# A change to a kernel

A Trainium2 kernel in Tile for eight cores. Each change is traced through the code before it is run; then its result is given, and at the end why.

## The inputs

From the reference program:

~~~python
kernel_name = 'mk_audio_tower_d1_tok_audfeat512_r4_853c15'
~~~

The reference program's inputs, by name, type and shape, before any split over the cores:

~~~text
x: bfloat16 [8, 64, 1000]
L0_tok_W1: bfloat16 [202, 808]
L0_tok_b1: bfloat16 [808]
L0_tok_W2: bfloat16 [808, 128]
L0_tok_b2: bfloat16 [128]
L0_attn_A: bfloat16 [32, 32]
L0_attn_B: bfloat16 [32, 128]
L0_attn_C: bfloat16 [128, 32]
L0_attn_D: bfloat16 [128]
L0_attn_log_dt: bfloat16 [128]
L0_attn_W_out: bfloat16 [128, 128]
L0_attn_b_out: bfloat16 [128]
L0_ffn_Wuz: bfloat16 [256, 128]
L0_ffn_buz: bfloat16 [256]
L0_ffn_Wwz: bfloat16 [256, 256]
L0_ffn_bwz: bfloat16 [256]
L0_ffn_Wur: bfloat16 [256, 128]
L0_ffn_bur: bfloat16 [256]
L0_ffn_Wwr: bfloat16 [256, 256]
L0_ffn_bwr: bfloat16 [256]
L0_ffn_Wu: bfloat16 [256, 128]
L0_ffn_bu: bfloat16 [256]
L0_ffn_Ww: bfloat16 [256, 256]
L0_ffn_bw: bfloat16 [256]
L0_ffn_Wo: bfloat16 [128, 256]
L0_ffn_bo: bfloat16 [128]
~~~

## The kernel

This version passes the check below.

~~~python
import numpy as np
import ml_dtypes
import concourse.bass as bass
import concourse.tile as tile
from concourse import mybir
DT = mybir.dt
AF = mybir.ActivationFunctionType
OP = mybir.AluOpType
ET = mybir.EngineType
F32, F16, BF = DT.float32, DT.float16, DT.bfloat16
L = 320
CHUNKS = [(0, 16), (16, 32), (32, 64), (64, 128), (128, 192), (192, 256), (256, 320)]
NDBL = 19
PI = float(np.pi)
def input_shard_spec():
    return {"x": (("core_a", "core_b", "hbm"), None, None)}
def _dft_table():
    n = np.arange(200)[:, None].astype(np.float64)
    k = np.arange(101)[None, :].astype(np.float64)
    ph = 2 * np.pi * ((n * k) % 200) / 200
    c, s = np.cos(ph), -np.sin(ph)
    s[:, 0] = 0.0
    s[:, 100] = 0.0
    out = np.zeros((128, 2, 2, 2, 101), ml_dtypes.bfloat16)
    for i, m in enumerate((c, s)):
        hi = m.astype(ml_dtypes.bfloat16)
        lo = (m - hi.astype(np.float64)).astype(ml_dtypes.bfloat16)
        for j, w in enumerate((hi, lo)):
            out[:, 0, j, i] = w[:128]
            out[:72, 1, j, i] = w[128:]
    ident = np.eye(128, dtype=ml_dtypes.bfloat16)
    return np.concatenate([ident, out.reshape(128, -1)], axis=1)
def kernel(tc, ins, outs):
    nc = tc.nc
    from contextlib import ExitStack
    with ExitStack() as es:
        sb = es.enter_context(tc.sbuf_pool(name="sb", bufs=1))
        def T(shape, dt, name):
            return sb.tile(shape, dt, name=name)
        mm = nc.tensor.matmul
        V, A_, G = nc.vector, nc.scalar, nc.gpsimd
        table = nc.inline_tensor(_dft_table(), name="dfttab")
        tab = T([128, 128 + 808], BF, "tab")
        x_sb = T([128, 3, 256], BF, "x_sb")
        xr = ins["x"][:, :, :].flatten().rearrange("(t p) -> t p", p=200)
        ld = T([128, 128], BF, "ld")
        a_bf = T([32, 32], BF, "a_bf")
        b_bf = T([32, 128], BF, "b_bf")
        c_bf = T([128, 32], BF, "c_bf")
        d_bf = T([128, 1], BF, "d_bf")
        w1a = T([102, 808], BF, "w1a")
        w1b = T([101, 808], BF, "w1b")
        w2 = T([101, 8, 128], BF, "w2")
        b2bc = T([128, 128], BF, "b2bc")
        bobc = T([128, 128], BF, "bobc")
        wout = T([128, 128], BF, "wout")
        wn = {k: T([128, 2, 256], BF, "wn" + k) for k in "rzc"}
        un = {k: T([128, 2, 128], BF, "un" + k) for k in "rzc"}
        won = T([128, 256], BF, "won")
        biasL = T([128, 3, 256], BF, "biasL")
        boP = T([128, 128], BF, "boP")
        ab16, an16 = T([102, L], F16, "ab16"), T([101, L], F16, "an16")
        ones = T([128, 128], BF, "ones")
        nhalf = T([128, 1], F32, "nhalf")
        tiny = T([128, 1], F32, "tiny")
        G.memset(nhalf[:], -0.5)
        G.memset(tiny[:], 1e-30)
        G.memset(x_sb[:, :, 200:256], 0.0)
        G.memset(x_sb[64:128, 2, 0:200], 0.0)
        G.memset(ab16[96:102, :], 1.0 / 32)
        G.memset(boP[:], 0.0)
        G.memset(biasL[:], 0.0)
        G.memset(ones[:], 1.0)
        suf = {"r": "r", "z": "z", "c": ""}
        sp, ac = nc.sync, nc.scalar
        sp.dma_start(out=ld[:], in_=ins["L0_attn_log_dt"][:].partition_broadcast(128))
        ac.dma_start(out=tab[:], in_=table[:, :])
        sp.dma_start(out=x_sb[:, 0, 0:200], in_=xr[0:128, :])
        sp.dma_start(out=a_bf[:], in_=ins["L0_attn_A"][:, :])
        sp.dma_start(out=x_sb[:, 1, 0:200], in_=xr[128:256, :])
        sp.dma_start(out=x_sb[:64, 2, 0:200], in_=xr[256:320, :])
        ac.dma_start(out=w1b[:], in_=ins["L0_tok_W1"][101:202, :])
        sp.dma_start(out=w1a[0:101, :], in_=ins["L0_tok_W1"][0:101, :])
        sp.dma_start(out=w1a[101:102, :], in_=ins["L0_tok_b1"][:].unsqueeze(0))
        sp.dma_start(out=w2[:], in_=ins["L0_tok_W2"][:, :].rearrange("(c p) d -> p c d", p=101))
        sp.dma_start(out=b2bc[:], in_=ins["L0_tok_b2"][:].partition_broadcast(128))
        sp.dma_start(out=b_bf[:], in_=ins["L0_attn_B"][:, :])
        sp.dma_start(out=wout[:], in_=ins["L0_attn_W_out"][:, :])
        sp.dma_start(out=c_bf[:], in_=ins["L0_attn_C"][:, :])
        sp.dma_start(out=d_bf[:], in_=ins["L0_attn_D"][:].unsqueeze(1))
        sp.dma_start(out=bobc[:], in_=ins["L0_attn_b_out"][:].partition_broadcast(128))
        for k in "rzc":
            sp.dma_start(out=wn[k][:], in_=ins["L0_ffn_Ww" + suf[k]][:, :].rearrange("(h p) d -> p h d", p=128))
            sp.dma_start(out=un[k][:], in_=ins["L0_ffn_Wu" + suf[k]][:, :].rearrange("(h p) d -> p h d", p=128))
        for i, k in enumerate("rzc"):
            sp.dma_start(out=biasL[0:1, i, :], in_=ins["L0_ffn_bu" + suf[k]][:].unsqueeze(0))
            sp.dma_start(out=biasL[1:2, i, :], in_=ins["L0_ffn_bw" + suf[k]][:].unsqueeze(0))
        sp.dma_start(out=won[:], in_=ins["L0_ffn_Wo"][:, :])
        sp.dma_start(out=boP[0:1, :], in_=ins["L0_ffn_bo"][:].unsqueeze(0))
        idb = tab[:, 0:128]
        dft = tab[:, 128:].rearrange("p (k j i f) -> p k j i f", k=2, j=2, i=2)
        id16 = T([128, 128], F16, "id16")
        id32 = T([32, 32], F32, "id32")
        I2 = T([32, 32], F32, "I2")
        pro = ExitStack()
        pp = pro.enter_context(tc.psum_pool(name="pp", bufs=1))
        pR, pP, pX, pRE, pIM, pH0, pH1, pW = [pp.tile([128, 512], F32, name="q" + n) for n in ("R", "P", "X", "RE", "IM", "H0", "H1", "W")]
        e = T([128, 128], F32, "e")
        A_.activation(e[:], ld[:], AF.Exp)
        V.tensor_copy(id32[:], tab[:32, 0:32])
        V.tensor_scalar(I2[:], id32[:], 2.0, None, op0=OP.mult)
        V.tensor_scalar(e[:], e[:], 1e-4, 1.0, op0=OP.max, op1=OP.min)
        dts = T([128, 1], F32, "dts")
        V.reduce_sum(dts[:], e[:], axis=mybir.AxisListType.X)
        mh = T([128, 2], F32, "mh")
        V.tensor_scalar(mh[:, 0:1], dts[:], -0.5 / 128, None, op0=OP.mult)
        V.tensor_scalar(mh[:, 1:2], dts[:], 1.0 / 128, None, op0=OP.mult)
        M = T([32, 32], F32, "M")
        V.scalar_tensor_tensor(M[:], a_bf[:], mh[:32, 0:1], id32[:], op0=OP.mult, op1=OP.add)
        Msq = T([32, 32], F32, "Msq")
        V.tensor_tensor(Msq[:], M[:], M[:], op=OP.mult)
        ss = T([32, 1], F32, "ss")
        V.reduce_sum(ss[:], Msq[:], axis=mybir.AxisListType.X)
        Dr = T([32, 1], F32, "Dr")
        G.tensor_tensor(Dr[:], ss[:], nhalf[:32, :], op=OP.pow)
        Mq = T([32, 32], F32, "Mq")
        V.tensor_scalar(Mq[:], M[:], Dr[:, 0:1], None, op0=OP.mult)
        MqT = T([32, 32], F32, "MqT")
        V.transpose(MqT[:], Mq[:])
        Rm = [T([32, 32], F32, f"Rm{i}") for i in range(3)]
        Pm = [T([32, 32], F32, f"Pm{i}") for i in range(2)]
        qR, qP = pR[:32, 0:32], pP[:32, 0:32]
        mm(qR, MqT[:], MqT[:], start=True, stop=True)
        V.scalar_tensor_tensor(Rm[0][:], qR, -1.0 / 32, id32[:], op0=OP.mult, op1=OP.add)
        V.tensor_tensor(Pm[0][:], Rm[0][:], id32[:], op=OP.add)
        for k in range(NDBL):
            a, b = k % 3, (k + 1) % 3
            mm(qR, Rm[a][:], Rm[a][:], start=True, stop=True)
            V.tensor_copy(Rm[b][:], qR)
            mm(qP, Rm[b][:], Pm[k % 2][:], start=True, stop=True)
            V.tensor_tensor(Pm[1 - k % 2][:], qP, Pm[k % 2][:], op=OP.add)
        P = Pm[NDBL % 2]
        Xm = T([32, 32], F32, "Xm")
        XT = T([32, 32], F32, "XT")
        Zm = T([32, 32], F32, "Zm")
        mm(qR, Mq[:], P[:], start=True, stop=True)
        mm(qP, P[:], Mq[:], start=True, stop=True)
        V.tensor_scalar(Xm[:], qR, 1.0 / 32, None, op0=OP.mult)
        V.tensor_scalar(XT[:], qP, 1.0 / 32, None, op0=OP.mult)
        mm(qR, MqT[:], Xm[:], start=True, stop=True)
        V.tensor_tensor(Zm[:], I2[:], qR, op=OP.subtract)
        mm(qP, Zm[:], XT[:], start=True, stop=True)
        invT = T([32, 32], F32, "invT")
        V.tensor_scalar(invT[:], qP, Dr[:, 0:1], None, op0=OP.mult)
        AbT = T([128, 128], F16, "AbT")
        BbT = T([128, 128], F16, "BbT")
        G.memset(AbT[:], 0.0)
        G.memset(BbT[:], 0.0)
        b32 = T([32, 128], F32, "b32")
        G.tensor_copy(b32[:], b_bf[:])
        pB = pR[:, 64:96]
        mm(pB, b32[:], invT[:], start=True, stop=True)
        V.tensor_scalar(BbT[:, 0:32], pB, mh[:, 1:2], None, op0=OP.mult)
        V.scalar_tensor_tensor(AbT[:32, 0:32], invT[:], 2.0, id32[:], op0=OP.mult, op1=OP.subtract)
        xT = T([128, 2, 384], BF, "xT")
        xb = pX[:, :].bitcast(BF)
        x16 = pX[:, :].bitcast(F16)
        g16 = T([101, 8, L], F16, "g16")
        h = T([128, 3, 128], F32, "h")
        hb2 = T([128, 3, 128], F32, "hb2")
        x1 = T([128, 3, 128], F16, "x1")
        x1T = T([128, 384], F16, "x1T")
        nj = (128, 128, 64)
        def layernorm(dst, src, nm, eng=None):
            n = src.shape[0]
            p0 = src.base_partition() if callable(src.base_partition) else src.base_partition
            st = T([128, 6], F32, "st" + nm)
            ag = T([128, 2], F32, "ag" + nm)
            rs = T([128, 1], F32, "rs" + nm)
            ve = T([128, 1], F32, "ve" + nm)
            sl = slice(p0, p0 + n)
            ops = [
                lambda: V.bn_stats(st[sl, :], src),
                lambda: V.bn_aggr(ag[sl, :], st[sl, :]),
                lambda: V.tensor_scalar(ve[sl, :], ag[sl, 1:2], 1e-5, None, op0=OP.add),
                lambda: G.tensor_tensor(rs[sl, :], ve[sl, :], nhalf[sl, :], op=OP.pow),
                lambda: (eng or V).tensor_scalar(dst, src, ag[sl, 0:1], rs[sl, 0:1], op0=OP.subtract, op1=OP.mult),
            ]
            return ops
        slices = ((0, 128, (0,)), (128, L, (1, 2)))
        f = {}
        for q, (a, b, js) in enumerate(slices):
            for n in ("re2", "im2", "xa", "sx", "sy", "s", "r", "den", "rec", "w", "at", "iq", "m", "q0"):
                f[n, q] = T([101, b - a], F32, f"{n}_{q}")
        def front(q):
            a, b, js = slices[q]
            o = 0 if q == 0 else 256
            n = 128 * len(js)
            for kh in range(2):
                for i, j in enumerate(js):
                    nc.tensor.transpose(xb[:, o + kh * n + i * 128:o + kh * n + i * 128 + 128], x_sb[:, j, kh * 128:kh * 128 + 128], idb)
            A_.activation(xT[:, :, a:a + n], xb[:, o:o + 2 * n].rearrange("p (k c) -> p k c", k=2), AF.Copy)
            RE, IM = pRE[:101, a:b], pIM[:101, a:b]
            for i, dst in enumerate((RE, IM)):
                c = 0
                for kh in range(2):
                    for j in range(2):
                        mm(dst, dft[:, kh, j, i, :], xT[:, kh, a:b], start=(c == 0), stop=(c == 3))
                        c += 1
            A_.activation(f["re2", q][:], RE, AF.Square)
            A_.activation(f["im2", q][:], IM, AF.Square)
            G.tensor_tensor(f["s", q][:], f["re2", q][:], f["im2", q][:], op=OP.add)
            A_.activation(f["xa", q][:], RE, AF.Abs)
        def mid(q):
            a, b, js = slices[q]
            RE, IM = pRE[:101, a:b], pIM[:101, a:b]
            A_.activation(f["r", q][:], f["s", q][:], AF.Sqrt)
            V.scalar_tensor_tensor(f["den", q][:], f["r", q][:], 1e-30, f["xa", q][:], op0=OP.max, op1=OP.add)
            V.reciprocal(f["rec", q][:], f["den", q][:])
            A_.activation(ab16[0:101, a:b], f["r", q][:], AF.Copy, scale=1.0 / 32)
            A_.activation(f["sx", q][:], RE, AF.Sign, bias=tiny[:101, 0:1])
            A_.activation(f["sy", q][:], IM, AF.Sign, bias=tiny[:101, 0:1])
            V.tensor_tensor(f["iq", q][:], IM, f["sx", q][:], op=OP.mult)
            G.tensor_tensor(f["m", q][:], f["sy", q][:], f["sx", q][:], op=OP.mult)
            G.tensor_tensor(f["q0", q][:], f["sy", q][:], f["m", q][:], op=OP.subtract)
            V.tensor_tensor(f["w", q][:], f["iq", q][:], f["rec", q][:], op=OP.mult)
        def back(q):
            a, b, js = slices[q]
            A_.activation(f["at", q][:], f["w", q][:], AF.Arctan)
            V.scalar_tensor_tensor(an16[:, a:b], f["q0", q][:], PI / 4, f["at", q][:], op0=OP.mult, op1=OP.add)
            for m in range(8):
                pm = (pH0, pH1)[m % 2][:101, 0:b - a]
                mm(pm, w1a[:, m * 101:(m + 1) * 101], ab16[:, a:b], start=True, stop=False)
                mm(pm, w1b[:, m * 101:(m + 1) * 101], an16[:, a:b], start=False, stop=True)
                er = T([101, b - a], F32, f"er{q}{m}")
                A_.activation(er[:], pm, AF.Erf, scale=float(32 / np.sqrt(2)))
                V.scalar_tensor_tensor(g16[:, m, a:b], er[:], 1.0, pm, op0=OP.add, op1=OP.mult)
            for j in js:
                n = nj[j]
                ph = (pRE, pIM, pH0)[j][:n, 384:512] if j < 2 else pH0[:n, 0:128]
                for m in range(8):
                    mm(ph, g16[:, m, j * 128:j * 128 + n], w2[:, m, :], start=(m == 0), stop=(m == 7))
                V.scalar_tensor_tensor(h[:n, j, :], ph, 16.0, b2bc[:n, :], op0=OP.mult, op1=OP.add)
                for g in layernorm(x1[:n, j, :], h[:n, j, :], f"a{j}"):
                    g()
                G.tensor_tensor(hb2[:n, j, :], h[:n, j, :], bobc[:n, :], op=OP.add)
                nc.tensor.transpose(x16[:, j * 128:j * 128 + n], x1[:n, j, :], id16[:n, :n])
                A_.activation(x1T[:, j * 128:j * 128 + n], x16[:, j * 128:j * 128 + n], AF.Copy)
        front(0)
        V.tensor_scalar(w1b[:], w1b[:], 1.0 / 16, None, op0=OP.mult)
        front(1)
        mid(0)
        mid(1)
        G.tensor_copy(id16[:], idb)
        back(0)
        back(1)
        W = {}
        wb = pW[:, :].bitcast(BF)
        for k in "rzc":
            W[k] = T([128, 2, 256], BF, "W" + k)
            for ih in range(2):
                for oh in range(2):
                    nc.tensor.transpose(wb[:, ih * 256 + oh * 128:ih * 256 + oh * 128 + 128], wn[k][:, oh, ih * 128:(ih + 1) * 128], idb)
            A_.activation(W[k][:].rearrange("p a b -> p (a b)"), wb[:, 0:512], AF.Copy)
        UW = T([128, 3, 256], BF, "UW")
        for i, k in enumerate("rzc"):
            for oh in range(2):
                nc.tensor.transpose(wb[:, i * 256 + oh * 128:i * 256 + oh * 128 + 128], un[k][:, oh, :], idb)
        A_.activation(UW[:].rearrange("p a b -> p (a b)"), wb[:, 0:768], AF.Copy)
        WoT = T([128, 2, 128], BF, "WoT")
        wtT = T([128, 128], BF, "wtT")
        for kh in range(2):
            nc.tensor.transpose(wb[:, kh * 128:kh * 128 + 128], won[:, kh * 128:(kh + 1) * 128], idb)
        nc.tensor.transpose(wb[:, 256:384], wout[:], idb)
        A_.activation(WoT[:].rearrange("p a b -> p (a b)"), wb[:, 0:256], AF.Copy)
        A_.activation(wtT[:], wb[:, 256:384], AF.Copy)
        WDT = T([128, 128], F16, "WDT")
        d32 = T([128, 1], F32, "d32")
        V.tensor_copy(d32[:], d_bf[:])
        V.tensor_scalar(WDT[:], wtT[:], d32[:, 0:1], None, op0=OP.mult)
        WCT = T([128, 128], F16, "WCT")
        G.memset(WCT[:], 0.0)
        mm(pW[:32, 256:384], c_bf[:], wtT[:], start=True, stop=True)
        V.tensor_copy(WCT[:32, :], pW[:32, 256:384])
        for j in range(3):
            n = nj[j]
            mm(pW[:n, 384:512], x1T[:, j * 128:j * 128 + n], WDT[:], start=True, stop=True)
            V.tensor_tensor(hb2[:n, j, :], pW[:n, 384:512], hb2[:n, j, :], op=OP.add)
        pro.close()
        ps = es.enter_context(tc.psum_pool(name="ps", bufs=1))
        RR = ps.tile([128, 2, 512], F32, name="RR")
        CC = ps.tile([128, 2, 512], F32, name="CC")
        ZZ = ps.tile([128, 2, 512], F32, name="ZZ")
        U = ps.tile([128, 512], F32, name="U")
        X = ps.tile([128, 512], F32, name="X")
        PB = {k: (b[:, 0, :], b[:, 1, :]) for k, b in (("r", RR), ("c", CC), ("z", ZZ))}
        mm(U[:, 0:L], BbT[:], x1T[:, 0:L], start=True, stop=True)
        S = T([128, 384], F16, "S")
        G.memset(S[:], 0.0)
        hist = T([128, L + 1, 4], F32, "hist")
        V.memset(hist[:, 0, :], 0.0)
        hv = lambda t: hist[:, t, :].rearrange("p (m i) -> p m i", i=2)[:, :, 1]
        hs16 = T([128, 2, 384], F16, "hs16")
        G.memset(hs16[:], 0.0)
        WS = T([128, 2, 256], F16, "WS")
        two = lambda n, dt: [T([128, 2], dt, n + str(i)) for i in range(2)]
        z, rh = two("z", F32), two("rh", F16)
        four = lambda n: [T([128, 2, 2], F32, n + str(i)) for i in range(2)]
        om, cv = four("om"), four("cv")
        for t in om:
            G.memset(t[:], 0.0)
        flat = lambda x: x[:].rearrange("p m i -> p (m i)")
        c16 = two("c16", F16)
        vp = [T([128, 2, 2], F16, f"vp{i}") for i in range(2)]
        h1 = T([128, 3, 128], F32, "h1")
        x2 = [T([128, 128], F16, f"x2_{i}") for i in range(2)]
        for t in x2:
            G.memset(t[:], 0.0)
        x2T = [T([128, 64], F16, f"x2T_{i}") for i in range(2)]
        o32 = T([128, 128], F32, "o32")
        mine = T([128, 3, 128], BF, "mine")
        G.memset(mine[:], 0.0)
        started = set()
        def wmm(bank, col, w, kh, m, rhs):
            mm(bank[m][:, col:col + 1], w[:, kh, m * 128:(m + 1) * 128], rhs, start=False, stop=True, skip_group_check=True)
        def ssm_mm(k):
            if 0 < k < L:
                mm(U[:, k:k + 1], AbT[:], S[:, k - 1:k], start=False, stop=True, skip_group_check=True)
        def ssm_act(k):
            if k < L:
                A_.activation(S[:, k:k + 1], U[:, k:k + 1], AF.Tanh)
        def bulk(ci, which):
            t0, t1 = CHUNKS[ci]
            for i, k in enumerate("rzc"):
                if k not in which:
                    continue
                for m in range(2):
                    bk = PB[k][m]
                    st = (k, m) not in started
                    started.add((k, m))
                    mm(bk[:, t0:t1], UW[:, i, m * 128:(m + 1) * 128], x2T[ci % 2][:, 0:t1 - t0], start=st, stop=False, skip_group_check=True)
                    mm(bk[:, t0:t1], biasL[:, i, m * 128:(m + 1) * 128], ones[:, 0:t1 - t0], start=False, stop=True, skip_group_check=True)
        def post(ci):
            t0, t1 = CHUNKS[ci]
            j = t0 // 128
            p1 = t1 - j * 128
            p0 = 0 if t1 <= 32 else t0 - j * 128
            sl = slice(p0, p1)
            hh = h1[sl, j, :]
            xx = x2[ci % 2]
            ln = layernorm(xx[sl, :], hh, f"b{ci}", G)
            off = t0 - j * 128
            def a_mm():
                mm(X[:, 0:128], S[:, j * 128:(j + 1) * 128], WCT[:], start=True, stop=True)
            def a_add():
                V.tensor_tensor(hh, X[sl, 0:128], hb2[sl, j, :], op=OP.add)
            def tr():
                mm(X[:, 0:t1 - t0], xx[:], id16[:, off:off + t1 - t0], start=True, stop=True)
            def cp():
                A_.activation(x2T[ci % 2][:, 0:t1 - t0], X[:, 0:t1 - t0], AF.Copy)
            return [
                [("pe", a_mm), ("dve", a_add)],
                [("dve", ln[0])],
                [("dve", ln[1])],
                [("dve", ln[2])],
                [("pool", ln[3]), ("pool", ln[4])],
                [("pe", tr)],
                [("act", cp), ("pe", lambda: bulk(ci, "r"))],
                [("pe0", lambda: bulk(ci, "c")), ("pe", lambda: bulk(ci, "z"))],
            ]
        def outp(t0, t1):
            j = t0 // 128
            sl = slice(t0 - j * 128, t1 - j * 128)
            def cv():
                A_.activation(hs16[:, :, t0:t1], hist[:, t0 + 1:t1 + 1, :].rearrange("p t (m i) -> p m t i", i=2)[:, :, :, 1], AF.Copy)
            def om_():
                for kh in range(2):
                    mm(X[:, 0:128], hs16[:, kh, j * 128:(j + 1) * 128], WoT[:, kh, :], start=(kh == 0), stop=False)
                mm(X[:, 0:128], ones[:], boP[:], start=False, stop=True)
            def sg():
                A_.activation(o32[sl, :], X[sl, 0:128], AF.Sigmoid)
            def ad():
                G.tensor_tensor(mine[sl, j, :], o32[sl, :], h1[sl, j, :], op=OP.add)
            return [[("act", cv)], [("pe", om_)], [("act", sg)], [("pool", ad)]]
        sched = {}
        def place(start, items):
            for i, it in enumerate(items):
                for slot, f in it:
                    sched.setdefault((start + i, slot), []).append(f)
        def run(t, slot):
            for f in sched.get((t, slot), []):
                f()
        with tc.manual_schedule(engines={ET.PE, ET.Activation, ET.DVE, ET.Pool}):
            nssm = CHUNKS[0][1]
            for k in range(nssm):
                ssm_mm(k)
                ssm_act(k)
            for it in post(0):
                for s in ("act", "pe", "pe0", "dve", "dve0", "pool"):
                    for slot, f in it:
                        if slot == s:
                            f()
            cur = nssm
            ci = 1
            tnow = 0
            for ci in range(1, len(CHUNKS)):
                done = (CHUNKS[ci][1] - nssm + 1) // 2
                place(done, post(ci))
            for t0 in range(0, 256, 64):
                place(t0 + 66 if t0 + 66 + 4 <= L else L, outp(t0, t0 + 64))
            for t in range(L):
                a, b = t % 2, 1 - t % 2
                RP = slice(408 + 2 * a, 410 + 2 * a)
                if t > 0:
                    for kh in range(2):
                        for m in range(2):
                            wmm(PB["r"], t, WS, kh, m, c16[b][:, kh:kh + 1])
                    ssm_act(cur)
                    cur += 1
                    for kh in range(2):
                        V.tensor_tensor(vp[b][:, kh, 1:2], om[b][:, kh, 1:2], c16[b][:, kh:kh + 1], op=OP.mult)
                    V.tensor_tensor_scan(hist[:, t, :], flat(om[b]), flat(cv[b]), 0.0, op0=OP.mult, op1=OP.add)
                    for kh, m in ((0, 1), (1, 0), (1, 1)):
                        wmm(PB["z"], t, W["z"], kh, m, vp[b][:, kh, 0:1])
                    ssm_mm(cur)
                    for kh in range(2):
                        for m in range(2):
                            wmm(PB["z"], t, W["z"], kh, m, vp[b][:, kh, 1:2])
                    A_.activation(RR[:, 0, RP], RR[:, :, t], AF.Sigmoid)
                    ssm_act(cur)
                    cur += 1
                    run(t, "dve0")
                    V.tensor_tensor(rh[a][:], RR[:, 0, RP], hv(t), op=OP.mult)
                A_.activation(om[a][:, 0, 1:2], ZZ[:, 0, t:t + 1], AF.Sigmoid, scale=-1.0)
                A_.activation(z[a][:], ZZ[:, :, t], AF.Sigmoid)
                A_.activation(om[a][:, 1, 1:2], ZZ[:, 1, t:t + 1], AF.Sigmoid, scale=-1.0)
                G.tensor_tensor(vp[a][:, :, 0], z[a][:], hv(t), op=OP.mult)
                G.tensor_tensor(cv[a][:, :, 1], z[a][:], hv(t), op=OP.mult)
                run(t, "pool")
                run(t, "pe0")
                ssm_mm(cur)
                if t > 0:
                    for m in range(2):
                        for kh in range(2):
                            wmm(PB["c"], t, W["c"], kh, m, rh[a][:, kh:kh + 1])
                if t < L - 1:
                    A_.activation(WS[:, 0, 192:256], W["r"][:, 0, 192:256], AF.Copy, scale=om[a][:, 0, 1:2])
                run(t, "act")
                for m in range(2):
                    A_.activation(c16[a][:, m:m + 1], PB["c"][m][:, t:t + 1], AF.Tanh)
                A_.activation(cv[a][:, :, 0], CC[:, :, t], AF.Tanh)
                run(t, "pe")
                if t < L - 1:
                    run(t, "dve")
                    V.tensor_scalar(WS[:, 0, 0:192], W["r"][:, 0, 0:192], om[a][:, 0, 1:2], None, op0=OP.mult)
                    V.tensor_scalar(WS[:, 1, :], W["r"][:, 1, :], om[a][:, 1, 1:2], None, op0=OP.mult)
                    for kh in range(2):
                        for m in range(2):
                            wmm(PB["r"], t + 1, W["r"], kh, m, vp[a][:, kh, 0:1])
                    wmm(PB["z"], t + 1, W["z"], 0, 0, vp[a][:, 0, 0:1])
                else:
                    run(t, "dve")
            a = (L - 1) % 2
            V.tensor_tensor_scan(hist[:, L, :], flat(om[a]), flat(cv[a]), 0.0, op0=OP.mult, op1=OP.add)
            for t in range(L, L + 8):
                for s in ("pe0", "act", "pe", "dve", "dve0", "pool"):
                    run(t, s)
            for it in outp(256, 320):
                for slot, f in it:
                    f()
        every = T([128, 8, 384], BF, "every")
        with tc.collective(replica_groups=[list(range(8))], shared_outs=[every[:]], sems=1) as cc:
            (recv,) = cc.sems
            cc.remote_dma_broadcast_einops(every[:], mine[:].rearrange("p a b -> p (a b)"), remote_sem=recv, repeat="R p f -> S p R f")
            cc.wait_inc(recv, 16, acquire=[every[:]])
        out = outs[0]
        ev = every[:].rearrange("p r (j d) -> p r j d", j=3)
        for j in range(2):
            (nc.sync if j else nc.scalar).dma_start(out=out[:, j * 128:(j + 1) * 128, :].rearrange("r p d -> p r d"), in_=ev[:, :, j, :])
        nc.sync.dma_start(out=out[:, 256:320, :].rearrange("r p d -> p r d"), in_=ev[:64, :, 2, :])
~~~

## The check

Each version is built for the chip and then run in the instruction-level simulator with its race detector on. The run must end, and the outputs must be finite and agree with the reference within bounds. A version can fail by a data race, a semaphore race, a deadlock, NaN or inf, wrong values, a read of memory that it has not written, or a refusal by the build. The simulator fills memory that was never written with NaN and refuses most reads of bytes that still belong to an earlier tile. Tile gives a tile its slot at its first write; tiles of one tag take their slots in the order in which the code first writes them, while other ready work may be reordered; a deadlock over slots is found when the kernel is built. The race detector takes semaphore waits and drains, with what follows from them, as order. Queue order serves between TensorE's matmuls and transposes, except in the row-tile case below; on another engine it does not order a compute instruction's write after an earlier compute instruction's read, whatever the distance. It also counts as data races, when nothing orders them, two engines on one PSUM bank and 32-partition quadrant, reads included; two matmuls from different row tiles of one tiling mode into one bank and quadrant; and two Pool instructions in which different Q7 cores both read or both write the same 16 partitions, the cores being counted from each operand's start partition. A wait on an engine's compute instruction covers its earlier compute instructions. Most reads of SBUF or PSUM bytes last written under another tensor's name are refused, padding included.

## Change 1, to the kernel above

~~~diff
--- before.py
+++ after.py
@@ -79,7 +79,7 @@
         sp.dma_start(out=a_bf[:], in_=ins["L0_attn_A"][:, :])
         sp.dma_start(out=x_sb[:, 1, 0:200], in_=xr[128:256, :])
         sp.dma_start(out=x_sb[:64, 2, 0:200], in_=xr[256:320, :])
-        ac.dma_start(out=w1b[:], in_=ins["L0_tok_W1"][101:202, :])
+        sp.dma_start(out=w1b[:], in_=ins["L0_tok_W1"][101:202, :])
         sp.dma_start(out=w1a[0:101, :], in_=ins["L0_tok_W1"][0:101, :])
         sp.dma_start(out=w1a[101:102, :], in_=ins["L0_tok_b1"][:].unsqueeze(0))
         sp.dma_start(out=w2[:], in_=ins["L0_tok_W2"][:, :].rearrange("(c p) d -> p c d", p=101))
@@ -102,69 +102,76 @@
         id16 = T([128, 128], F16, "id16")
         id32 = T([32, 32], F32, "id32")
         I2 = T([32, 32], F32, "I2")
+        pk = es.enter_context(tc.psum_pool(name="pk", bufs=1))
+        U = pk.tile([128, 512], F32, name="U")
+        X = pk.tile([128, 512], F32, name="X")
         pro = ExitStack()
         pp = pro.enter_context(tc.psum_pool(name="pp", bufs=1))
-        pR, pP, pX, pRE, pIM, pH0, pH1, pW = [pp.tile([128, 512], F32, name="q" + n) for n in ("R", "P", "X", "RE", "IM", "H0", "H1", "W")]
-        e = T([128, 128], F32, "e")
-        A_.activation(e[:], ld[:], AF.Exp)
-        V.tensor_copy(id32[:], tab[:32, 0:32])
-        V.tensor_scalar(I2[:], id32[:], 2.0, None, op0=OP.mult)
-        V.tensor_scalar(e[:], e[:], 1e-4, 1.0, op0=OP.max, op1=OP.min)
-        dts = T([128, 1], F32, "dts")
-        V.reduce_sum(dts[:], e[:], axis=mybir.AxisListType.X)
-        mh = T([128, 2], F32, "mh")
-        V.tensor_scalar(mh[:, 0:1], dts[:], -0.5 / 128, None, op0=OP.mult)
-        V.tensor_scalar(mh[:, 1:2], dts[:], 1.0 / 128, None, op0=OP.mult)
-        M = T([32, 32], F32, "M")
-        V.scalar_tensor_tensor(M[:], a_bf[:], mh[:32, 0:1], id32[:], op0=OP.mult, op1=OP.add)
-        Msq = T([32, 32], F32, "Msq")
-        V.tensor_tensor(Msq[:], M[:], M[:], op=OP.mult)
-        ss = T([32, 1], F32, "ss")
-        V.reduce_sum(ss[:], Msq[:], axis=mybir.AxisListType.X)
-        Dr = T([32, 1], F32, "Dr")
-        G.tensor_tensor(Dr[:], ss[:], nhalf[:32, :], op=OP.pow)
-        Mq = T([32, 32], F32, "Mq")
-        V.tensor_scalar(Mq[:], M[:], Dr[:, 0:1], None, op0=OP.mult)
-        MqT = T([32, 32], F32, "MqT")
-        V.transpose(MqT[:], Mq[:])
+        pR, pP, pRE, pIM, pH0, pH1 = [pp.tile([128, 512], F32, name="q" + n) for n in ("R", "P", "RE", "IM", "H0", "H1")]
+        plan = []
+        def at(t, *fns):
+            for fn in fns:
+                plan.append((t, len(plan), fn))
+        e, dts, mh = T([128, 128], F32, "e"), T([128, 1], F32, "dts"), T([128, 2], F32, "mh")
+        M, Msq, Mq, MqT, Xm, XT, Zm, invT = [T([32, 32], F32, n) for n in ("M", "Msq", "Mq", "MqT", "Xm", "XT", "Zm", "invT")]
+        ss, Dr = T([32, 1], F32, "ss"), T([32, 1], F32, "Dr")
         Rm = [T([32, 32], F32, f"Rm{i}") for i in range(3)]
         Pm = [T([32, 32], F32, f"Pm{i}") for i in range(2)]
+        AbT, BbT = T([128, 128], F16, "AbT"), T([128, 128], F16, "BbT")
+        b32 = T([32, 128], F32, "b32")
         qR, qP = pR[:32, 0:32], pP[:32, 0:32]
-        mm(qR, MqT[:], MqT[:], start=True, stop=True)
-        V.scalar_tensor_tensor(Rm[0][:], qR, -1.0 / 32, id32[:], op0=OP.mult, op1=OP.add)
-        V.tensor_tensor(Pm[0][:], Rm[0][:], id32[:], op=OP.add)
-        for k in range(NDBL):
-            a, b = k % 3, (k + 1) % 3
-            mm(qR, Rm[a][:], Rm[a][:], start=True, stop=True)
-            V.tensor_copy(Rm[b][:], qR)
-            mm(qP, Rm[b][:], Pm[k % 2][:], start=True, stop=True)
-            V.tensor_tensor(Pm[1 - k % 2][:], qP, Pm[k % 2][:], op=OP.add)
-        P = Pm[NDBL % 2]
-        Xm = T([32, 32], F32, "Xm")
-        XT = T([32, 32], F32, "XT")
-        Zm = T([32, 32], F32, "Zm")
-        mm(qR, Mq[:], P[:], start=True, stop=True)
-        mm(qP, P[:], Mq[:], start=True, stop=True)
-        V.tensor_scalar(Xm[:], qR, 1.0 / 32, None, op0=OP.mult)
-        V.tensor_scalar(XT[:], qP, 1.0 / 32, None, op0=OP.mult)
-        mm(qR, MqT[:], Xm[:], start=True, stop=True)
-        V.tensor_tensor(Zm[:], I2[:], qR, op=OP.subtract)
-        mm(qP, Zm[:], XT[:], start=True, stop=True)
-        invT = T([32, 32], F32, "invT")
-        V.tensor_scalar(invT[:], qP, Dr[:, 0:1], None, op0=OP.mult)
-        AbT = T([128, 128], F16, "AbT")
-        BbT = T([128, 128], F16, "BbT")
+        AX = mybir.AxisListType.X
         G.memset(AbT[:], 0.0)
         G.memset(BbT[:], 0.0)
-        b32 = T([32, 128], F32, "b32")
-        G.tensor_copy(b32[:], b_bf[:])
+        at(11.1, lambda: A_.activation(e[:], ld[:], AF.Exp),
+           lambda: V.tensor_copy(id32[:], tab[:32, 0:32]),
+           lambda: V.tensor_scalar(e[:], e[:], 1e-4, 1.0, op0=OP.max, op1=OP.min),
+           lambda: V.reduce_sum(dts[:], e[:], axis=AX),
+           lambda: V.tensor_scalar(mh[:, 0:1], dts[:], -0.5 / 128, None, op0=OP.mult),
+           lambda: V.scalar_tensor_tensor(M[:], a_bf[:], mh[:32, 0:1], id32[:], op0=OP.mult, op1=OP.add),
+           lambda: V.tensor_tensor(Msq[:], M[:], M[:], op=OP.mult),
+           lambda: V.reduce_sum(ss[:], Msq[:], axis=AX),
+           lambda: G.tensor_tensor(Dr[:], ss[:], nhalf[:32, :], op=OP.pow))
+        at(13.5, lambda: V.tensor_scalar(mh[:, 1:2], dts[:], 1.0 / 128, None, op0=OP.mult),
+           lambda: V.tensor_scalar(I2[:], id32[:], 2.0, None, op0=OP.mult))
+        at(14.1, lambda: V.tensor_scalar(Mq[:], M[:], Dr[:, 0:1], None, op0=OP.mult),
+           lambda: V.transpose(MqT[:], Mq[:]))
+        TA = 14.7
+        at(TA, lambda: mm(qR, MqT[:], MqT[:], start=True, stop=True),
+           lambda: V.scalar_tensor_tensor(Rm[0][:], qR, -1.0 / 32, id32[:], op0=OP.mult, op1=OP.add),
+           lambda: V.tensor_tensor(Pm[0][:], Rm[0][:], id32[:], op=OP.add))
+        DA = 0.604
+        def dbl(k):
+            a, b = k % 3, (k + 1) % 3
+            t = TA + DA * (k + 1)
+            at(t, lambda: mm(qR, Rm[a][:], Rm[a][:], start=True, stop=True))
+            if k > 0:
+                upd(k - 1, t + 0.01)
+            at(t + 0.29, lambda: V.tensor_copy(Rm[b][:], qR))
+        def upd(k, t):
+            b = (k + 1) % 3
+            at(t, lambda: mm(qP, Rm[b][:], Pm[k % 2][:], start=True, stop=True))
+            at(t + 0.3, lambda: V.tensor_tensor(Pm[1 - k % 2][:], qP, Pm[k % 2][:], op=OP.add))
+        for k in range(NDBL):
+            dbl(k)
+        TE = TA + DA * (NDBL + 1)
+        upd(NDBL - 1, TE)
+        P = Pm[NDBL % 2]
         pB = pR[:, 64:96]
-        mm(pB, b32[:], invT[:], start=True, stop=True)
-        V.tensor_scalar(BbT[:, 0:32], pB, mh[:, 1:2], None, op0=OP.mult)
-        V.scalar_tensor_tensor(AbT[:32, 0:32], invT[:], 2.0, id32[:], op0=OP.mult, op1=OP.subtract)
+        at(TE + 0.6, lambda: mm(qR, Mq[:], P[:], start=True, stop=True),
+           lambda: mm(qP, P[:], Mq[:], start=True, stop=True),
+           lambda: V.tensor_scalar(Xm[:], qR, 1.0 / 32, None, op0=OP.mult),
+           lambda: V.tensor_scalar(XT[:], qP, 1.0 / 32, None, op0=OP.mult))
+        at(TE + 1.2, lambda: mm(qR, MqT[:], Xm[:], start=True, stop=True),
+           lambda: V.tensor_tensor(Zm[:], I2[:], qR, op=OP.subtract))
+        at(TE + 1.8, lambda: mm(qP, Zm[:], XT[:], start=True, stop=True),
+           lambda: V.tensor_scalar(invT[:], qP, Dr[:, 0:1], None, op0=OP.mult))
+        at(TE + 2.4, lambda: mm(pB, b32[:], invT[:], start=True, stop=True),
+           lambda: V.scalar_tensor_tensor(AbT[:32, 0:32], invT[:], 2.0, id32[:], op0=OP.mult, op1=OP.subtract),
+           lambda: V.tensor_scalar(BbT[:, 0:32], pB, mh[:, 1:2], None, op0=OP.mult))
+        TS = TE + 3.1
         xT = T([128, 2, 384], BF, "xT")
-        xb = pX[:, :].bitcast(BF)
-        x16 = pX[:, :].bitcast(F16)
+        xb = X[:, :].bitcast(BF)
         g16 = T([101, 8, L], F16, "g16")
         h = T([128, 3, 128], F32, "h")
         hb2 = T([128, 3, 128], F32, "hb2")
@@ -192,111 +199,118 @@
         for q, (a, b, js) in enumerate(slices):
             for n in ("re2", "im2", "xa", "sx", "sy", "s", "r", "den", "rec", "w", "at", "iq", "m", "q0"):
                 f[n, q] = T([101, b - a], F32, f"{n}_{q}")
-        def front(q):
+        def dftmm(dst, i, a, b):
+            c = 0
+            for kh in range(2):
+                for j in range(2):
+                    mm(dst, dft[:, kh, j, i, :], xT[:, kh, a:b], start=(c == 0), stop=(c == 3))
+                    c += 1
+        def tok(q, tx, tc_, td, tq, ts, tr, txa, tsx, tsy, tden, tiq, trec, tw, tat, tan, tab_):
             a, b, js = slices[q]
-            o = 0 if q == 0 else 256
-            n = 128 * len(js)
+            o, n = (0, 128) if q == 0 else (256, 256)
+            RE, IM = pRE[:101, a:b], pIM[:101, a:b]
+            F = lambda nm: f[nm, q][:]
             for kh in range(2):
                 for i, j in enumerate(js):
-                    nc.tensor.transpose(xb[:, o + kh * n + i * 128:o + kh * n + i * 128 + 128], x_sb[:, j, kh * 128:kh * 128 + 128], idb)
-            A_.activation(xT[:, :, a:a + n], xb[:, o:o + 2 * n].rearrange("p (k c) -> p k c", k=2), AF.Copy)
-            RE, IM = pRE[:101, a:b], pIM[:101, a:b]
-            for i, dst in enumerate((RE, IM)):
-                c = 0
-                for kh in range(2):
-                    for j in range(2):
-                        mm(dst, dft[:, kh, j, i, :], xT[:, kh, a:b], start=(c == 0), stop=(c == 3))
-                        c += 1
-            A_.activation(f["re2", q][:], RE, AF.Square)
-            A_.activation(f["im2", q][:], IM, AF.Square)
-            G.tensor_tensor(f["s", q][:], f["re2", q][:], f["im2", q][:], op=OP.add)
-            A_.activation(f["xa", q][:], RE, AF.Abs)
-        def mid(q):
+                    at(tx[i], lambda kh=kh, i=i, j=j: nc.tensor.transpose(xb[:, o + kh * n + i * 128:o + kh * n + i * 128 + 128], x_sb[:, j, kh * 128:kh * 128 + 128], idb))
+            at(tc_, lambda: A_.activation(xT[:, :, a:a + n], xb[:, o:o + 2 * n].rearrange("p (k c) -> p k c", k=2), AF.Copy))
+            at(td, lambda: dftmm(RE, 0, a, b), lambda: dftmm(IM, 1, a, b))
+            at(tq, lambda: A_.activation(F("re2"), RE, AF.Square), lambda: A_.activation(F("im2"), IM, AF.Square))
+            at(ts, lambda: (V if q == 0 else G).tensor_tensor(F("s"), F("re2"), F("im2"), op=OP.add))
+            at(txa, lambda: A_.activation(F("xa"), RE, AF.Abs))
+            at(tr, lambda: A_.activation(F("r"), F("s"), AF.Sqrt))
+            at(tsx, lambda: A_.activation(F("sx"), RE, AF.Sign, bias=tiny[:101, 0:1]))
+            at(tsy, lambda: A_.activation(F("sy"), IM, AF.Sign, bias=tiny[:101, 0:1]),
+               lambda: G.tensor_tensor(F("m"), F("sy"), F("sx"), op=OP.mult),
+               lambda: G.tensor_tensor(F("q0"), F("sy"), F("m"), op=OP.subtract))
+            at(tab_, lambda: A_.activation(ab16[0:101, a:b], F("r"), AF.Copy, scale=1.0 / 32))
+            at(tden, lambda: V.scalar_tensor_tensor(F("den"), F("r"), 1e-30, F("xa"), op0=OP.max, op1=OP.add))
+            at(tiq, lambda: V.tensor_tensor(F("iq"), IM, F("sx"), op=OP.mult))
+            for i, t in enumerate(trec):
+                at(t, lambda i=i: V.reciprocal(f["rec", q][:, i * 64:i * 64 + 64], f["den", q][:, i * 64:i * 64 + 64]))
+            at(tw, lambda: V.tensor_tensor(F("w"), F("iq"), F("rec"), op=OP.mult))
+            at(tat, lambda: A_.activation(F("at"), F("w"), AF.Arctan))
+            at(tan, lambda: V.scalar_tensor_tensor(an16[:, a:b], F("q0"), PI / 4, F("at"), op0=OP.mult, op1=OP.add))
+        def w1(q, t0, dt_, lag):
             a, b, js = slices[q]
-            RE, IM = pRE[:101, a:b], pIM[:101, a:b]
-            A_.activation(f["r", q][:], f["s", q][:], AF.Sqrt)
-            V.scalar_tensor_tensor(f["den", q][:], f["r", q][:], 1e-30, f["xa", q][:], op0=OP.max, op1=OP.add)
-            V.reciprocal(f["rec", q][:], f["den", q][:])
-            A_.activation(ab16[0:101, a:b], f["r", q][:], AF.Copy, scale=1.0 / 32)
-            A_.activation(f["sx", q][:], RE, AF.Sign, bias=tiny[:101, 0:1])
-            A_.activation(f["sy", q][:], IM, AF.Sign, bias=tiny[:101, 0:1])
-            V.tensor_tensor(f["iq", q][:], IM, f["sx", q][:], op=OP.mult)
-            G.tensor_tensor(f["m", q][:], f["sy", q][:], f["sx", q][:], op=OP.mult)
-            G.tensor_tensor(f["q0", q][:], f["sy", q][:], f["m", q][:], op=OP.subtract)
-            V.tensor_tensor(f["w", q][:], f["iq", q][:], f["rec", q][:], op=OP.mult)
-        def back(q):
-            a, b, js = slices[q]
-            A_.activation(f["at", q][:], f["w", q][:], AF.Arctan)
-            V.scalar_tensor_tensor(an16[:, a:b], f["q0", q][:], PI / 4, f["at", q][:], op0=OP.mult, op1=OP.add)
             for m in range(8):
                 pm = (pH0, pH1)[m % 2][:101, 0:b - a]
-                mm(pm, w1a[:, m * 101:(m + 1) * 101], ab16[:, a:b], start=True, stop=False)
-                mm(pm, w1b[:, m * 101:(m + 1) * 101], an16[:, a:b], start=False, stop=True)
                 er = T([101, b - a], F32, f"er{q}{m}")
-                A_.activation(er[:], pm, AF.Erf, scale=float(32 / np.sqrt(2)))
-                V.scalar_tensor_tensor(g16[:, m, a:b], er[:], 1.0, pm, op0=OP.add, op1=OP.mult)
-            for j in js:
-                n = nj[j]
-                ph = (pRE, pIM, pH0)[j][:n, 384:512] if j < 2 else pH0[:n, 0:128]
-                for m in range(8):
-                    mm(ph, g16[:, m, j * 128:j * 128 + n], w2[:, m, :], start=(m == 0), stop=(m == 7))
-                V.scalar_tensor_tensor(h[:n, j, :], ph, 16.0, b2bc[:n, :], op0=OP.mult, op1=OP.add)
-                for g in layernorm(x1[:n, j, :], h[:n, j, :], f"a{j}"):
-                    g()
-                G.tensor_tensor(hb2[:n, j, :], h[:n, j, :], bobc[:n, :], op=OP.add)
-                nc.tensor.transpose(x16[:, j * 128:j * 128 + n], x1[:n, j, :], id16[:n, :n])
-                A_.activation(x1T[:, j * 128:j * 128 + n], x16[:, j * 128:j * 128 + n], AF.Copy)
-        front(0)
-        V.tensor_scalar(w1b[:], w1b[:], 1.0 / 16, None, op0=OP.mult)
-        front(1)
-        mid(0)
-        mid(1)
-        G.tensor_copy(id16[:], idb)
-        back(0)
-        back(1)
-        W = {}
-        wb = pW[:, :].bitcast(BF)
-        for k in "rzc":
-            W[k] = T([128, 2, 256], BF, "W" + k)
+                at(t0 + dt_ * m, lambda m=m, pm=pm: mm(pm, w1a[:, m * 101:(m + 1) * 101], ab16[:, a:b], start=True, stop=False),
+                   lambda m=m, pm=pm: mm(pm, w1b[:, m * 101:(m + 1) * 101], an16[:, a:b], start=False, stop=True))
+                at(t0 + dt_ * m + 0.4, lambda pm=pm, er=er: A_.activation(er[:], pm, AF.Erf, scale=float(32 / np.sqrt(2))))
+                at(t0 + dt_ * m + lag, lambda m=m, pm=pm, er=er: V.scalar_tensor_tensor(g16[:, m, a:b], er[:], 1.0, pm, op0=OP.add, op1=OP.mult))
+        def w2ln(j, t):
+            n = nj[j]
+            ph = (pRE, pIM, pH0)[j][:n, 384:512]
+            tb = (pRE, pIM, pH0)[j][:, 0:64].bitcast(F16)
+            for m in range(8):
+                at(t, lambda m=m: mm(ph, g16[:, m, j * 128:j * 128 + n], w2[:, m, :], start=(m == 0), stop=(m == 7)))
+            ln = layernorm(x1[:n, j, :], h[:n, j, :], f"a{j}")
+            at(t + 1.1, lambda: V.scalar_tensor_tensor(h[:n, j, :], ph, 16.0, b2bc[:n, :], op0=OP.mult, op1=OP.add))
+            at(t + 1.5, ln[0], lambda: G.tensor_tensor(hb2[:n, j, :], h[:n, j, :], bobc[:n, :], op=OP.add))
+            at(t + 1.9, ln[1])
+            at(t + 2.2, ln[2], ln[3])
+            at(t + 3.0, ln[4])
+            at(t + 3.5, lambda: nc.tensor.transpose(tb[:, 0:n], x1[:n, j, :], id16[:n, :n]),
+               lambda: A_.activation(x1T[:, j * 128:j * 128 + n], tb[:, 0:n], AF.Copy))
+        def hbd(j, t):
+            n = nj[j]
+            at(t, lambda: mm(X[:n, 384:512], x1T[:, j * 128:j * 128 + n], WDT[:], start=True, stop=True),
+               lambda: V.tensor_tensor(hb2[:n, j, :], X[:n, 384:512], hb2[:n, j, :], op=OP.add))
+        tok(0, tx=(11.9,), tc_=12.3, td=12.8, tq=13.65, ts=14.2, txa=13.9, tr=14.0, tsx=15.5, tsy=16.2, tab_=16.25,
+            tden=TA + DA + 0.35, tiq=TA + DA * 5 + 0.3, trec=(TA + DA * 2 + 0.35, TA + DA * 3 + 0.35), tw=TA + DA * 5 + 0.35, tat=17.9, tan=TA + DA * 7 + 0.35)
+        tok(1, tx=(13.0, 13.1), tc_=13.3, td=13.7, tq=15.55, ts=15.6, txa=16.9, tr=16.4, tsx=18.6, tsy=18.7, tab_=18.5,
+            tden=TA + DA * 6 + 0.35, tiq=TA + DA * 13 + 0.35, trec=(TA + DA * 8 + 0.35, TA + DA * 13 + 0.35, TA + DA * 14 + 0.35),
+            tw=TA + DA * 15 + 0.35, tat=TA + DA * 15 + 0.8, tan=TA + DA * 16 + 0.35)
+        at(13.4, lambda: V.tensor_scalar(w1b[:], w1b[:], 1.0 / 16, None, op0=OP.mult))
+        at(15.0, lambda: G.tensor_copy(id16[:], idb))
+        at(18.0, lambda: G.tensor_copy(b32[:], b_bf[:]))
+        w1(0, TA + DA * 8 - 0.1, DA / 2, 0.85)
+        w2ln(0, TA + DA * 13 + 0.15)
+        w1(1, TA + DA * 17, 0.43, 0.9)
+        TB1 = TA + DA * 17 + 4.4
+        w2ln(1, TB1)
+        w2ln(2, TB1 + 0.9)
+        W = {k: T([128, 2, 256], BF, "W" + k) for k in "rzc"}
+        UW = T([128, 3, 256], BF, "UW")
+        WoT, wtT = T([128, 2, 128], BF, "WoT"), T([128, 128], BF, "wtT")
+        WDT, WCT = T([128, 128], F16, "WDT"), T([128, 128], F16, "WCT")
+        d32 = T([128, 1], F32, "d32")
+        def wprep(k, t):
             for ih in range(2):
                 for oh in range(2):
-                    nc.tensor.transpose(wb[:, ih * 256 + oh * 128:ih * 256 + oh * 128 + 128], wn[k][:, oh, ih * 128:(ih + 1) * 128], idb)
-            A_.activation(W[k][:].rearrange("p a b -> p (a b)"), wb[:, 0:512], AF.Copy)
-        UW = T([128, 3, 256], BF, "UW")
-        for i, k in enumerate("rzc"):
-            for oh in range(2):
-                nc.tensor.transpose(wb[:, i * 256 + oh * 128:i * 256 + oh * 128 + 128], un[k][:, oh, :], idb)
-        A_.activation(UW[:].rearrange("p a b -> p (a b)"), wb[:, 0:768], AF.Copy)
-        WoT = T([128, 2, 128], BF, "WoT")
-        wtT = T([128, 128], BF, "wtT")
-        for kh in range(2):
-            nc.tensor.transpose(wb[:, kh * 128:kh * 128 + 128], won[:, kh * 128:(kh + 1) * 128], idb)
-        nc.tensor.transpose(wb[:, 256:384], wout[:], idb)
-        A_.activation(WoT[:].rearrange("p a b -> p (a b)"), wb[:, 0:256], AF.Copy)
-        A_.activation(wtT[:], wb[:, 256:384], AF.Copy)
-        WDT = T([128, 128], F16, "WDT")
-        d32 = T([128, 1], F32, "d32")
-        V.tensor_copy(d32[:], d_bf[:])
-        V.tensor_scalar(WDT[:], wtT[:], d32[:, 0:1], None, op0=OP.mult)
-        WCT = T([128, 128], F16, "WCT")
-        G.memset(WCT[:], 0.0)
-        mm(pW[:32, 256:384], c_bf[:], wtT[:], start=True, stop=True)
-        V.tensor_copy(WCT[:32, :], pW[:32, 256:384])
-        for j in range(3):
-            n = nj[j]
-            mm(pW[:n, 384:512], x1T[:, j * 128:j * 128 + n], WDT[:], start=True, stop=True)
-            V.tensor_tensor(hb2[:n, j, :], pW[:n, 384:512], hb2[:n, j, :], op=OP.add)
-        pro.close()
-        ps = es.enter_context(tc.psum_pool(name="ps", bufs=1))
-        RR = ps.tile([128, 2, 512], F32, name="RR")
-        CC = ps.tile([128, 2, 512], F32, name="CC")
-        ZZ = ps.tile([128, 2, 512], F32, name="ZZ")
-        U = ps.tile([128, 512], F32, name="U")
-        X = ps.tile([128, 512], F32, name="X")
-        PB = {k: (b[:, 0, :], b[:, 1, :]) for k, b in (("r", RR), ("c", CC), ("z", ZZ))}
-        mm(U[:, 0:L], BbT[:], x1T[:, 0:L], start=True, stop=True)
+                    at(t + 0.11 * (2 * ih + oh), lambda ih=ih, oh=oh: nc.tensor.transpose(xb[:, ih * 256 + oh * 128:ih * 256 + oh * 128 + 128], wn[k][:, oh, ih * 128:(ih + 1) * 128], idb))
+            at(t + 0.7, lambda: A_.activation(W[k][:].rearrange("p a b -> p (a b)"), xb[:, 0:512], AF.Copy))
+        def uprep(t):
+            for i, k in enumerate("rzc"):
+                for oh in range(2):
+                    at(t + 0.11 * (2 * i + oh), lambda i=i, k=k, oh=oh: nc.tensor.transpose(xb[:, i * 256 + oh * 128:i * 256 + oh * 128 + 128], un[k][:, oh, :], idb))
+            at(t + 0.9, lambda: A_.activation(UW[:].rearrange("p a b -> p (a b)"), xb[:, 0:768], AF.Copy))
+        def oprep(t):
+            for kh in range(2):
+                at(t, lambda kh=kh: nc.tensor.transpose(xb[:, kh * 128:kh * 128 + 128], won[:, kh * 128:(kh + 1) * 128], idb))
+            at(t, lambda: nc.tensor.transpose(xb[:, 256:384], wout[:], idb))
+            at(t + 0.6, lambda: A_.activation(wtT[:], xb[:, 256:384], AF.Copy),
+               lambda: A_.activation(WoT[:].rearrange("p a b -> p (a b)"), xb[:, 0:256], AF.Copy),
+               lambda: G.tensor_copy(d32[:], d_bf[:]))
+            at(t + 1.0, lambda: mm(X[:32, 256:384], c_bf[:], wtT[:], start=True, stop=True))
+            at(t + 1.1, lambda: G.tensor_scalar(WDT[:], wtT[:], d32[:, 0:1], None, op0=OP.mult))
+            at(t + 1.35, lambda: V.tensor_copy(WCT[:32, :], X[:32, 256:384]))
+        wprep("r", 21.3)
+        wprep("z", 22.7)
+        wprep("c", 24.1)
+        uprep(25.4)
+        oprep(27.2)
+        hbd(0, TS + 0.6)
+        hbd(1, TB1 + 5.0)
+        hbd(2, TB1 + 5.6)
+        uB = lambda a, b: mm(U[:, a:b], BbT[:], x1T[:, a:b], start=(a == 0), stop=True, skip_group_check=True)
+        at(TS, lambda: uB(0, 128))
+        at(TB1 + 5.5, lambda: uB(128, L))
         S = T([128, 384], F16, "S")
         G.memset(S[:], 0.0)
+        G.memset(WCT[:], 0.0)
         hist = T([128, L + 1, 4], F32, "hist")
         V.memset(hist[:, 0, :], 0.0)
         hv = lambda t: hist[:, t, :].rearrange("p (m i) -> p m i", i=2)[:, :, 1]
@@ -390,11 +404,18 @@
         def run(t, slot):
             for f in sched.get((t, slot), []):
                 f()
+        nssm = CHUNKS[0][1]
+        for k in range(nssm):
+            at(TS + 0.4 + 0.424 * k, lambda k=k: ssm_mm(k), lambda k=k: ssm_act(k))
         with tc.manual_schedule(engines={ET.PE, ET.Activation, ET.DVE, ET.Pool}):
-            nssm = CHUNKS[0][1]
-            for k in range(nssm):
-                ssm_mm(k)
-                ssm_act(k)
+            for t, _, fn in sorted(plan, key=lambda p: p[:2]):
+                fn()
+            pro.close()
+            ps = es.enter_context(tc.psum_pool(name="ps", bufs=1))
+            RR = ps.tile([128, 2, 512], F32, name="RR")
+            CC = ps.tile([128, 2, 512], F32, name="CC")
+            ZZ = ps.tile([128, 2, 512], F32, name="ZZ")
+            PB = {k: (b[:, 0, :], b[:, 1, :]) for k, b in (("r", RR), ("c", CC), ("z", ZZ))}
             for it in post(0):
                 for s in ("act", "pe", "pe0", "dve", "dve0", "pool"):
                     for slot, f in it:
~~~

### Trace

1. The diff in order.
   - The `w1b` load moves from the ACT queue to the SP queue.
   - `U` and `X` become tiles of a long-lived PSUM pool `pk`, and the prologue pool drops `pX` and `pW`, keeping six tiles. `xb` now aliases `X`.
   - The prologue's instructions become lambdas stored by `at(t, ...)` in `plan`, each with a number.
   - The inverse chain gets times from TA, DA, TE.
   - `front`, `mid` and `back` become `tok`, `w1` and `w2ln`, and the weight work becomes `wprep`, `uprep`, `oprep` and `hbd`. Transposes of `x1` go to `tb` in pRE, pIM and pH0.
   - The U matmul is split in two by `uB`.
   - The SSM start is added to the plan. Inside `manual_schedule` the plan is run in sorted order, then `pro.close()` runs and RR, CC and ZZ are made.

2. Emission order first. `for t, _, fn in sorted(plan, key=lambda p: p[:2])` sorts by time, ties by insertion. No instruction is created before its `fn()` runs, so the numbers are the program order from which Tile derives its dependencies. A consumer with a smaller time than its producer is emitted before it, and no dependency on the later write can hold it back. Every producer and consumer pair therefore needs its numbers compared.

3. PSUM space. `pk` has U and X at one 2 KiB bank each, and `pp` has six, for 8 banks, which is what the Trainium skill's PSUM page gives per partition. After `pro.close()`, RR, CC and ZZ take two each, six again. The space closes.

4. Do late-bound names break the lambdas? `f` is rebound by `for slot, f in it` only after the plan loop has finished. `a`, `b`, `t` and `k` are locals of `dbl`, `upd`, `tok` and the rest, or are bound as defaults. `P` is assigned once. Closed.

5. Inverse chain. TE = 14.7 + 0.604 * 20 = 26.78.
   - k=0: the square is at 15.304, reading Rm[0] written at 14.7; the copy to Rm[1] is at 15.594.
   - k=1: the square is at 15.908, and `upd(0)` at 15.918 reads Rm[1] and Pm[0]; its add is at 16.218.
   - k=18: the square is at 26.176, and its copy to Rm[1] at 26.466 comes before `upd(18)` at 26.78, whose add at 27.08 writes Pm[1]. `P = Pm[19 % 2]` is Pm[1], read at 27.38.
   - `b32` is written at 18.0 and read at 29.18. `I2` is written at 13.5 and read at 27.98.
   All in order.

6. `tok(0, ...)`, in its own numbers.
   - The transposes at 11.9 fill `xb` columns 0:256, and the copy at 12.3 reads exactly these.
   - `dftmm` at 12.8 reads xT[:, :, 0:128], with tab from the DMA.
   - The squares at `tq=13.65` write re2 and im2. Abs is at 13.9.
   - `at(ts, lambda: (V if q == 0 else G).tensor_tensor(F("s"), ...))` has `ts=14.2`.
   - `at(tr, lambda: A_.activation(F("r"), F("s"), AF.Sqrt))` has `tr=14.0`.

7. Does anything put the add before the Sqrt in spite of that? The arguments are keywords, so no position shift explains it. The key is `p[:2]`, so 14.0 sorts ahead of 14.2 whatever the insertion order. `f["s", 0]` is created by `T([101, b - a], F32, f"{n}_{q}")`, and its only writer in the kernel is that V add. No memset covers it. The scalar instruction is thus traced when s_0 has no written byte. `manual_schedule` names Activation and DVE among its engines, and in any case no data dependency from a later write to this read exists. The question ends at a failure: the Sqrt reads a tile never written.

8. The rest of slice 0. `den` is at 15.654, after r at 14.0 and xa at 13.9. `rec` is at 16.258 and 16.862, two pieces of 64 covering 128. `iq` is at 18.02 after sx at 15.5. `tw` = 14.7 + 3.02 + 0.35 = 18.07, while `tat=17.9`. So the Arctan of `F("w")` is also emitted before w_0 is written, with no earlier writer of w_0. This is a second instance of the same fault. `tan` is 19.278 and `w1(0)` starts at 19.432, in order.

9. Slice 1, for comparison: squares 15.55, s 15.6, r 16.4, xa 16.9, den 18.674. The three reciprocals run from 19.882 to 23.506, iq is at 22.902, w 24.11, Arctan 24.56, an16 24.718 and `w1(1)` 24.968. All are in order, 192 columns in three pieces of 64. Only slice 0 is inverted.

10. Later parts. `w1(0)`'s last g16 write is at 19.432 + 2.114 + 0.85 = 22.396, before `w2ln(0)` at 22.702. `w1(1)` ends at 28.878, before TB1 = 29.368. x1T for j=0 is written at 26.202, for j=1 at 32.868 and for j=2 at 33.768; `uB(0,128)` is at 29.88 and `uB(128, L)` at 34.868. WDT is written at 28.3, before `hbd(0)` at 30.48. WCT's memset is issued before the plan loop, and its copy is at 28.55. `G.tensor_scalar` for WDT has SBUF operands only, legal on an engine that the PSUM page bars from PSUM. These close.

11. Weighing. The decisive access is the slice-0 Sqrt at 14.0 against its input's only write at 14.2. It is fixed by the emitted order, so it holds on every schedule, and it is met before the Arctan at 17.9. Unwritten bytes would read as NaN, but the tile has received no bytes at all when it is read, so the failure expected first is the refused read of unwritten memory rather than a NaN carried onward. The forecast is a failure by a read before any write.

Verdict before the run: it reads memory that it has not written, or goes out of bounds (chance of passing: 4 in 100).

### Result

The version read memory that it had not written, or went out of bounds.

~~~text
concourse.bass_interp.WorkerFailure: Worker process crashed during simulation: 1 (exit code 1), 2 (exit code 1), 3 (exit code 1), 4 (exit code 1), 5 (exit code 1), 6 (exit code 1), 7 (exit code 1), 8 (exit code 1)
Worker 1 raised RuntimeError: Attempt to read data for sbuf tensor s_0_213 (id: 68) accessed memory that's uninitialized
(The other workers' errors are in this exception's `raised`, and on stderr.)
~~~

## Trying a fix

Step 7 found it: s_0_213 is slice 0's `s`, read at 14.0, written at 14.2; step 8 adds the Arctan. Also `w1` refills pm (0.604 and 0.86 later) before the multiply at `lag` 0.85 and 0.9 reads it. Both orders need restoring.

~~~diff
--- before.py
+++ after.py
@@ -259,6 +259,6 @@
             at(t, lambda: mm(X[:n, 384:512], x1T[:, j * 128:j * 128 + n], WDT[:], start=True, stop=True),
                lambda: V.tensor_tensor(hb2[:n, j, :], X[:n, 384:512], hb2[:n, j, :], op=OP.add))
-        tok(0, tx=(11.9,), tc_=12.3, td=12.8, tq=13.65, ts=14.2, txa=13.9, tr=14.0, tsx=15.5, tsy=16.2, tab_=16.25,
-            tden=TA + DA + 0.35, tiq=TA + DA * 5 + 0.3, trec=(TA + DA * 2 + 0.35, TA + DA * 3 + 0.35), tw=TA + DA * 5 + 0.35, tat=17.9, tan=TA + DA * 7 + 0.35)
+        tok(0, tx=(11.9,), tc_=12.3, td=12.8, tq=13.65, ts=14.2, txa=13.9, tr=14.25, tsx=15.5, tsy=16.2, tab_=16.25,
+            tden=TA + DA + 0.35, tiq=TA + DA * 5 + 0.3, trec=(TA + DA * 2 + 0.35, TA + DA * 3 + 0.35), tw=TA + DA * 5 + 0.35, tat=18.2, tan=TA + DA * 7 + 0.35)
         tok(1, tx=(13.0, 13.1), tc_=13.3, td=13.7, tq=15.55, ts=15.6, txa=16.9, tr=16.4, tsx=18.6, tsy=18.7, tab_=18.5,
             tden=TA + DA * 6 + 0.35, tiq=TA + DA * 13 + 0.35, trec=(TA + DA * 8 + 0.35, TA + DA * 13 + 0.35, TA + DA * 14 + 0.35),
@@ -267,7 +267,7 @@
         at(15.0, lambda: G.tensor_copy(id16[:], idb))
         at(18.0, lambda: G.tensor_copy(b32[:], b_bf[:]))
-        w1(0, TA + DA * 8 - 0.1, DA / 2, 0.85)
+        w1(0, TA + DA * 8 - 0.1, DA / 2, 0.55)
         w2ln(0, TA + DA * 13 + 0.15)
-        w1(1, TA + DA * 17, 0.43, 0.9)
+        w1(1, TA + DA * 17, 0.43, 0.8)
         TB1 = TA + DA * 17 + 4.4
         w2ln(1, TB1)
~~~

Sqrt at 14.25 follows s at 14.2 and precedes den at 15.654; Arctan at 18.2 lies between w at 18.07 and an16 at 19.278. Lags 0.55 and 0.8 follow Erf at 0.4 and precede the refills at 0.604 and 0.86. No tile or count changes. The remaining risk is a fault hidden so far in the pool change inside `manual_schedule` or in the split U matmul; a pass is likely. Chance of passing: 84 in 100.

The patched version passed the check.

The pass confirms that the four numbers together suffice; no run tested one alone, so the harm of the Arctan and `pm` orders rests on the code. The patch cures the faults and adds no dependency beyond the reads' own. It gives up a little of the planned spacing: the Sqrt and Arctan come later in the order, the multiplies earlier. The patched version was not run on a chip.

## Why change 1 failed

The sort key sets the program order, and Tile derives its dependencies from it: a read gets none on a write emitted later, and one emitted after a refill of its bank takes the refill's data. The first half shows in the check's ban on unwritten reads; the second follows from the code. Before the change, `front`, `mid` and `back` wrote each access after its producer and before the next refill. A chip would be harmed too (not run): by the code, the Sqrt takes whatever bytes SBUF holds.

The trace in hindsight. The forecast was right, and by the real cause. Steps 2, 6 and 7 decided it. Step 8's Arctan is real in the code too, though the run did not reach it; the patched version has 18.2.

The trace missed one inversion. Step 10 compares the last g16 write of `w1(0)` with `w2ln(0)`, but not each multiply's read of `pm` with the matmul of `m + 2`, which starts that bank again. For m from 0 to 5 that matmul came first in both slices, so the multiply would have paired the Erf of m with the product of m + 2. This makes step 9's "Only slice 0 is inverted" false: `w1(1, TA + DA * 17, 0.43, 0.9)` inverts slice 1 as well. No run showed it, since the first failing read stopped the simulation.

Recounted: TE 26.78, TB1 29.368, `uB(128, L)` 34.868 and the slice-1 times agree, except that `an16` of slice 1 is at 14.7 + 9.664 + 0.35 = 24.714, not step 9's 24.718. It changes no order, since 24.714 lies after the Arctan at 24.56 and before `w1(1)` at 24.968.

To carry over. When straight-line code becomes a list sorted by hand-written times, compare the time of every read with the write before it and with the next write to the same bytes, for each call's own numbers: one call can be in order while its sibling is inverted, and a late read of a reused bank is not refused as unwritten where the refill wrote those bytes under the same tile's name: here it could show only in the values.
